# A change to a kernel

A Trainium2 kernel in raw Bass. Each change is traced through the code before it is run; then its result is given, and at the end why.

## The inputs

From the reference program:

~~~python
kernel_name = 'mk_adaln_d2_jaxref_r8_2a34aa'
~~~

The reference program's inputs, by name, type and shape:

~~~text
L0_attn_x: float32 [4, 512, 128]
L0_attn_W_qkv: float32 [128, 384]
L0_attn_W_out: float32 [128, 128]
L0_ffn_w_router: float32 [128, 8]
L0_ffn_w1: float32 [8, 128, 512]
L0_ffn_b1: float32 [8, 512]
L0_ffn_w2: float32 [8, 512, 128]
L0_ffn_b2: float32 [8, 128]
L0_c: float32 [4, 128]
L0_wmod: float32 [128, 768]
L1_attn_Wqkv: float32 [128, 384]
L1_attn_Wproj: float32 [128, 128]
L1_attn_lambda_q1: float32 [64]
L1_attn_lambda_k1: float32 [64]
L1_attn_lambda_q2: float32 [64]
L1_attn_lambda_k2: float32 [64]
L1_ffn_gate_w: float32 [8, 128]
L1_ffn_w1: float32 [8, 448, 128]
L1_ffn_w2: float32 [8, 128, 448]
L1_ffn_w3: float32 [8, 448, 128]
L1_c: float32 [4, 128]
L1_wmod: float32 [128, 768]
~~~

## The kernel

This version passes the check below. Parts that the changes do not touch are left out, as marked.

~~~python
import math
from contextlib import ExitStack
import numpy as np
import concourse.bass as bass
from concourse import mybir
F32 = mybir.dt.float32
BF16 = mybir.dt.bfloat16
I32 = mybir.dt.int32
F16 = mybir.dt.float16
ALU = mybir.AluOpType
ACT = mybir.ActivationFunctionType
AX = mybir.AxisListType
P = 128
B, T, D = 4, 512, 128
NI = T // P
NT = B * NI
H0, HD = 16, 8
E = 8
# ... lines 19 to 29 left out
    def link(self, ins):
        self.step(ins)
        self.wait()
# ... lines 33 to 48 left out
    return tok.astype(np.float32), np.stack(feat, axis=1).astype(np.float32)
AHEAD = 4
YR = 3
def most_tiles(choices):
    return (B * T * choices + E * (P - 1)) // P
TABLE = 16 + P
class Norm:
    def __init__(self, nc, sb, name, xn, buf, semaphore):
# ... lines 57 to 62 left out
        self.var_ready, self.rstd_ready, self.line_ready, self.xn_ready = (
            semaphore(name + n) for n in ("var_ready", "rstd_ready", "line_ready", "xn_ready"))
    def variances(self, ch, b):
# ... lines 66 to 71 left out
        self.nc.vector.tensor_scalar(self.veps[:, b * NI:(b + 1) * NI], self.mv[:, b * NI:(b + 1) * NI, 1], EPS, None,
                                     ALU.add).then_inc(self.var_ready, 1)
    def deviations(self, gp, b):
        gp.wait_ge(self.var_ready, b + 1)
        self.nc.gpsimd.tensor_tensor(self.rstd[:, b * NI:(b + 1) * NI], self.veps[:, b * NI:(b + 1) * NI],
                                     self.minus_half[:, 0:NI], ALU.pow).then_inc(self.rstd_ready, 1)
    def lines(self, ve, b):
        ve.wait_ge(self.rstd_ready, b + 1)
        self.nc.vector.scalar_tensor_tensor(self.line[:, b * NI:(b + 1) * NI], self.mv[:, b * NI:(b + 1) * NI, 0], -1.0,
                                            self.rstd[:, b * NI:(b + 1) * NI], ALU.mult, ALU.mult).then_inc(self.line_ready, 1)
# ... lines 82 to 87 left out
HALF = 2 * NI
class Router:
    ROWS_T, BACK, LOGITS, RANKS, SLOTS = 2, 3, (1, 7), (4, 5), 6
    def __init__(self, nc, dram, sb, ps, layer, xn, h_t, enter):
        self.nc, self.dram, self.sb, self.ps, self.layer = nc, dram, sb, ps, layer
        self.K = K = layer + 1
        self.S = S = most_tiles(K)
        def buf(name, shape, dt=F32):
            return enter(nc.sbuf_tensor(f"r_{name}{layer}", shape, dt))
        def semaphore(name):
            return taken(nc, sb, f"r_{name}{layer}")
        self.norm = Norm(nc, sb, "", xn, buf, semaphore)
# ... lines 100 to 109 left out
        self.chosen = buf("chosen", [P, K, NT, E], BF16)
        self.both = buf("both", [P, NT, E], BF16)
        self.member = self.both[:] if K == 2 else self.chosen[:, 0]
        self.own = buf("own", [P, K, NT, E])
        self.pos_f = buf("pos_f", [P, K, NT])
        self.pos = buf("pos", [P, K, NT], I32)
        self.slot = buf("slot", [P, 2, K, NT], I32)
# ... lines 117 to 121 left out
        self.tile_of = buf("tile_of", [P, K, NT])
        self.in_place = buf("in_place", [P, K, NT, P], F16)
        self.in_tile = buf("in_tile", [P, K, NT, S], F16)
        self.rows = buf("rows", [P, K, NT, S], F16)
        self.past = buf("past", [1, S, E])
        self.eid_f = buf("eid_f", [1, S])
        self.eid = buf("eid", [1, S], I32)
# ... lines 129 to 135 stand in the diff
             "ranks_mm", "one_hot_ready", "slots_mm", "rows_ready", "weight_ready"))
    def shared_tail(self, ve):
        norm, nc = self.norm, self.nc
        for t in range(NT - 2, NT):
            last = nc.vector.tensor_scalar(self.xn[:, t, :], self.sb["x"][:, t, :], norm.mv[:, t, 0:1], norm.rstd[:, t:t + 1],
                                           ALU.subtract, ALU.mult)
        last.then_inc(self.tail_ready, 1)
    def choose(self, ve, ch, half):
# ... lines 144 to 152 left out
        for k in range(self.K):
            if k:
                ch.link(nc.vector.scalar_tensor_tensor(self.rest[:, t], self.chosen[:, 0, t], MASKED, self.shifted[:, t],
                                                       ALU.mult, ALU.add))
# ... lines 157 to 159 left out
            ch.link(nc.vector.scalar_tensor_tensor(self.first[:, t], left[:, t], 0.0, falling, ALU.is_ge, ALU.mult))
            ch.link(nc.vector.tensor_reduce(self.lead[:, t], self.first[:, t], AX.X, ALU.max))
            picked = nc.vector.tensor_tensor(self.chosen[:, k, t], self.first[:, t], wide(self.lead[:, t]), ALU.is_equal)
            if self.K == 1:
# ... lines 164 to 166 left out
        if self.K == 2:
            nc.vector.tensor_tensor(self.both[:, t], self.chosen[:, 0, t], self.chosen[:, 1, t], ALU.add
                                    ).then_inc(self.member_ready, 1)
    def places(self, ve, ch, half):
        nc, t, K = self.nc, slice(half * HALF, (half + 1) * HALF), self.K
# ... lines 172 to 174 left out
        for k in range(K):
            ch.step(nc.vector.tensor_tensor(self.own[:, k, t], rank, self.chosen[:, k, t], ALU.mult))
        ch.wait()
        ch.link(nc.vector.tensor_reduce(self.pos_f[:, :, t], self.own[:, :, t], AX.X, ALU.add))
        ch.link(nc.vector.tensor_copy(self.pos[:, :, t], self.pos_f[:, :, t]))
        ch.step(nc.vector.tensor_scalar(self.slot[:, 0, :, t], self.pos[:, :, t], 7, None, ALU.logical_shift_right))
        ch.link(nc.vector.tensor_scalar(self.slot[:, 1, :, t], self.pos[:, :, t], P - 1, None, ALU.bitwise_and))
        numbers = self.sb["table"][:, 16:16 + P]
        for k in range(K):
            ch.step(nc.vector.tensor_tensor(self.in_place[:, k, t], numbers.unsqueeze(1).to_broadcast([P, HALF, P]),
                                            self.slot[:, 1, k, t].unsqueeze(2).to_broadcast([P, HALF, P]), ALU.is_equal))
    def bases(self, ve, ch):
        nc, table = self.nc, self.sb["table"]
        ve.wait_ge(self.ranks_mm, 2)
        count = self.ps[:, self.RANKS[1], HALF * E:(HALF + 1) * E]
        ch.step(nc.vector.memset(self.ones_e[:], 1.0))
        ch.link(nc.vector.tensor_tensor(self.more[:], count.unsqueeze(2).to_broadcast([P, E, 16]),
                                        table[:, 0:16].unsqueeze(1).to_broadcast([P, E, 16]), ALU.is_gt))
        ch.link(nc.vector.tensor_reduce(self.tiles[:], self.more[:], AX.X, ALU.add))
        ch.link(nc.vector.tensor_tensor_scan(self.upto[:], self.ones_e[:], self.tiles[:], 0.0, ALU.mult, ALU.add))
        ch.link(nc.vector.tensor_tensor(self.base[:], self.upto[:], self.tiles[:], ALU.subtract))
    def one_hots(self, ve, ch):
        nc, K, S = self.nc, self.K, self.S
        numbers = self.sb["table"][:, 16:16 + S]
        base = self.base[:].unsqueeze(1).to_broadcast([P, K * NT, E])
        ch.link(nc.vector.tensor_tensor(self.own[:].rearrange("p k t e -> p (k t) e"),
                                        self.chosen[:].rearrange("p k t e -> p (k t) e"), base, ALU.mult))
        ch.link(nc.vector.tensor_reduce(self.tile_of[:], self.own[:], AX.X, ALU.add))
        ch.link(nc.vector.tensor_tensor(self.tile_of[:], self.tile_of[:], self.slot[:, 0], ALU.add))
        ch.link(nc.vector.tensor_tensor(self.in_tile[:].rearrange("p k t s -> p (k t) s"),
                                        numbers.unsqueeze(1).to_broadcast([P, K * NT, S]),
                                        self.tile_of[:].rearrange("p k t -> p (k t)").unsqueeze(2).to_broadcast([P, K * NT, S]),
                                        ALU.is_equal))
        for k in range(K):
            last = nc.vector.tensor_tensor(self.rows[:, k], self.in_tile[:, k],
                                           self.sb["tokens"][:].unsqueeze(2).to_broadcast([P, NT, S]), ALU.mult)
            if k + 1 < K:
                ch.step(last)
        last.then_inc(self.one_hot_ready, 1)
    def experts_of(self, ve, ch):
        nc, S = self.nc, self.S
        ch.link(nc.vector.tensor_tensor(self.past[:], self.sb["table"][0:1, 16:16 + S].unsqueeze(2).to_broadcast([1, S, E]),
                                        self.upto[0:1, :].unsqueeze(1).to_broadcast([1, S, E]), ALU.is_ge))
        ch.link(nc.vector.tensor_reduce(self.eid_f[:], self.past[:], AX.X, ALU.add))
        ch.link(nc.vector.tensor_scalar(self.eid[:], self.eid_f[:], float(E - 1), None, ALU.min))
    def sources(self, ve, ch):
        nc, K, S = self.nc, self.K, self.S
        ve.wait_ge(self.slots_mm, 1)
        slots = self.ps[:, self.SLOTS, 0:K * S].rearrange("p (k s) -> p k s", k=K)
        found = slots[:, 0]
        if K == 2:
            ch.step(nc.vector.tensor_copy(self.found[:], slots[:, 0]))
            ch.wait()
# ... lines 228 to 237 stand in the diff
        ve.wait_ge(self.rows_ready, 1)
    def normalise(self, ac, b):
        if b < B - 1:
            self.norm.normalise(ac, b)
            return
# ... lines 243 to 252 left out
    def rows_back(self, ac, b):
        ac.wait_ge(self.back_mm, b + 1)
        self.nc.scalar.copy(self.h[:, b * NI:(b + 1) * NI, :].rearrange("p i d -> p (i d)"), self.ps[:, self.back_bank(b), :]
                            ).then_inc(self.h_ready, 1)
    def weights(self, ac):
        ac.wait_ge(self.member_ready, 2)
        if self.K == 1:
# ... lines 260 to 282 left out
    def back(self, pe, b):
# ... lines 284 to 309 left out
    def slots(self, pe):
        nc, S = self.nc, self.S
# ... lines 312 to 322 left out
def phase_first(nc, dram, sb, ps, router, q_buffers):
    x_sb, PS, mod_t, gates, ident = sb["x"], ps, sb["mod_t"], sb["gates"], sb["ident"]
    with ExitStack() as ctx:
        def buf(name, shape, dt=F32):
            return ctx.enter_context(nc.sbuf_tensor(name, shape, dt))
        def semaphore(name):
# ... lines 329 to 359 left out
        norm = Norm(nc, sb, "n_", xn, buf, semaphore)
# ... lines 361 to 402 left out
        def _(gp):
            nc.gpsimd.memset(v_one[:, :, :, D:], 1.0).then_inc(ones_ready, 1)
            nc.gpsimd.memset(sb["minus_half"][:], -0.5).then_inc(pool, 1)
            gp.wait_ge(pool, 1)
            def rotate(b):
                gp.wait_ge(q_prod, 2 * b + 2)
                nc.gpsimd.tensor_tensor(qr[:, b, :], qc[:, b, :], qs[:, b, :], ALU.add).then_inc(q_rot, 1)
                gp.wait_ge(k_prod, 2 * b + 2)
                to, straight, crossed = (w[:, b].rearrange("p i (h d) -> p (i h) d", d=HD) for w in (kr, kc, ks))
                for low in (slice(0, HD // 2), slice(HD // 2, HD)):
                    other = slice(HD // 2 - low.start, HD - low.start)
                    nc.gpsimd.tensor_tensor(to[:, :, low], straight[:, :, low], crossed[:, :, other], ALU.add).then_inc(k_rot, 1)
            def gate_weights(b):
                gp.wait_ge(spread_ready, b + 1)
                nc.gpsimd.tensor_tensor(wo_b[:, b, :], wo[:], gates[:, b, 0, 0, :], ALU.mult).then_inc(wo_ready, 1)
# ... lines 418 to 421 left out
            gp.wait_ge(attn_in, 2 * 16)
# ... lines 423 to 432 left out
        def _(ve):
            ch = Chain(ve, dve)
            def columns(layer, bank):
                raw = PS[:, bank, 0:16].rearrange("p (n a b) -> p n a b", n=2, a=2)
                ch.step(nc.vector.tensor_copy(mod_t[:, layer, :, 0, :], raw[:, :, 0, :]))
                nc.vector.tensor_scalar(mod_t[:, layer, :, 1, :], raw[:, :, 1, :], 1.0, None, ALU.add).then_inc(modt_ready, 1)
            def gate_rows():
# ... lines 440 to 447 left out
                nc.vector.scalar_tensor_tensor(gate_c[:], gabs[:], 0.25, gsign[:], ALU.max, ALU.mult).then_inc(gates_ready, 1)
            def rope(b):
                ve.wait_ge(q_mm, b + 1)
                nc.vector.tensor_tensor(qc[:, b, :], PS[:, 0, :], rope_f[:, 0, :], ALU.mult).then_inc(q_prod, 1)
                nc.vector.tensor_tensor(qs[:, b, :], PS[:, 1, :], rope_f[:, 1, :], ALU.mult).then_inc(q_prod, 1)
                ve.wait_ge(k_mm, b + 1)
                for n, dst in enumerate((kc, ks)):
                    nc.vector.tensor_tensor(
                        dst[:, b].rearrange("p i (h d) -> p i h d", d=HD),
                        kv_of[:, :, 0:D].rearrange("p i (h d) -> p i h d", d=HD),
                        rope_t[:, n].unsqueeze(2).to_broadcast([P, NI, H0, HD]), ALU.mult).then_inc(k_prod, 1)
            def features(b):
                ve.wait_ge(k_exp, b + 1)
                nc.vector.scalar_tensor_tensor(k_feat[:, b], kr[:, b], 0.0, ke[:, b], ALU.max, ALU.add).then_inc(kf_ready, 1)
                ve.wait_ge(q_exp, b + 1)
                nc.vector.scalar_tensor_tensor(q_feat[:, b], qr[:, b], 0.0, qe[:, b], ALU.max, ALU.add).then_inc(qf_ready, 1)
            def blocks(b):
                ve.wait_ge(kv_mm, b + 1)
                nc.vector.tensor_tensor(bd[:, b, :], PS[:, 7, 0:D + H0], bdmask[:], ALU.mult).then_inc(bd_ready, 1)
            def outputs(b):
# ... lines 468 to 470 left out
                nc.vector.tensor_tensor(o[:, b].rearrange("p i (h d) -> p i h d", d=HD),
                                        nd_of[:, :, 0:D].rearrange("p i (h d) -> p i h d", d=HD),
                                        rden[:, b].unsqueeze(3).to_broadcast([P, NI, H0, HD]), ALU.mult).then_inc(o_ready, 1)
            def residual(b):
                ve.wait_ge(out_mm, b + 1)
                xb = x_sb[:, b * NI:(b + 1) * NI, :]
                nc.vector.tensor_tensor(xb, xb, PS[:, 0, :].rearrange("p (i d) -> p i d", d=D), ALU.add).then_inc(x_ready, 1)
# ... lines 478 to 605 left out
        def _(pe):
# ... lines 607 to 725 left out
            router.back(pe, 1)
# ... lines 727 to 729 left out
            router.back(pe, 2)
# ... lines 731 to 734 left out
            router.back(pe, 3)
            router.slots(pe)
            tensor(pe)
def experts_programs(nc, dram, sb, ps, layer, router, ctx):
    K = layer + 1
    F = (F0, F1)[layer]
    FC = F // 4
    S = most_tiles(K)
    x_sb, PS, ident = sb["x"], ps, sb["ident"]
    eid, source, home = router.eid, router.source, router.home
    h_rows, back_rows = dram["h_rows"], dram["back_rows"]
    L = f"{layer}"
    def buf(name, shape, dt=F32):
        return ctx.enter_context(nc.sbuf_tensor(name + L, shape, dt))
    def semaphore(name):
        return taken(nc, sb, name + L)
    gate = buf("f_gate", [P, K, NT]) if layer else sb["gate0"]
# ... lines 752 to 757 left out
    y = [buf(f"f_y{q}_", [P, D]) for q in range(YR)]
    if layer:
        back = buf("f_back", [P, NT, K, D])
# ... lines 761 to 763 left out
    hg_in = [semaphore(f"f_hg_in{q}_") for q in range(AHEAD)]
    y_out = [semaphore(f"f_y_out{q}_") for q in range(YR)]
    eid_ready = semaphore("f_eid_ready")
    (hgt_mm, hgt_ready, low_mm, up_mm, low_ready, hid_ready, down_mm, y_ready, sil_ready, x_ready, out_done
     ) = (semaphore("f_" + n) for n in (
         "hgt_mm", "hgt_ready", "low_mm", "up_mm", "low_ready", "hid_ready", "down_mm", "y_ready", "sil_ready",
         "x_ready", "out_done"))
    w_a, w_b = semaphore("f_w_a"), semaphore("f_w_b")
    sb["y_out"] = [(y_out[q], 16 * ((S - 1 - q) // YR + 1)) for q in range(YR)]
    back_in = [semaphore(f"f_back_in{b}_") for b in range(B)] if layer else None
    def w_first(e):
        w = sb["w_up"][layer][0][:, bass.ds(e, 1), :].rearrange("p a f -> p (a f)")
        return w if layer else w[:, 0:F // 2]
    def w_second(e):
# ... lines 778 to 784 stand in the diff
            for half in range(2):
                sp.dma_start(sb["w_down"][1][0:F1 // 4, half * (E // 2):(half + 1) * (E // 2)],
                             dram["w2_1"][:, half * (E // 2):(half + 1) * (E // 2)]).then_inc(loaded, 16)
            router.rows_out(sp)
            for q in range(YR):
                sp.wait_ge(y_out[q], 16 * ((S - 1 - q) // YR + 1))
            for b in range(B):
                sp.dma_start(back[:, b * NI:(b + 1) * NI, :, :],
                             back_rows[b * T * K:(b + 1) * T * K, :].rearrange("(p i k) d -> p i k d", p=P, k=K)
                             ).then_inc(back_in[b], 16)
# ... lines 795 to 799 left out
    def gpsimd(gp):
        if layer:
            for b in range(B):
                router.norm.deviations(gp, b)
        def gather(s):
            if s >= AHEAD:
                gp.wait_ge(hgt_mm, s - AHEAD + 1)
            nc.gpsimd.indirect_dma_start(
                out=hg[s % AHEAD][:], out_offset=None, in_=h_rows[:, :],
                in_offset=bass.IndirectOffsetOnAxis(ap=source[:, s:s + 1], axis=0)).then_inc(hg_in[s % AHEAD], 16)
        def scatter(s):
            gp.wait_ge(y_ready, s + 1)
            nc.gpsimd.indirect_dma_start(
                out=back_rows[:, :], out_offset=bass.IndirectOffsetOnAxis(ap=home[:, s:s + 1], axis=0),
                in_=y[s % YR][:], in_offset=None).then_inc(y_out[s % YR], 16)
        gp.wait_ge(router.h_out, 16 * B)
        gp.wait_ge(router.rows_ready, 1)
        for s in range(AHEAD):
            gather(s)
# ... lines 819 to 829 stand in the diff
        ch = Chain(ve, dve)
        if layer:
            router.norm.variances(ch, 0)
            router.norm.variances(ch, 1)
            router.norm.lines(ve, 0)
            router.norm.variances(ch, 2)
# ... lines 836 to 849 left out
        def gates():
            ve.wait_ge(router.weight_ready, 1)
            if K == 1:
                ch.link(nc.vector.tensor_reduce(total[:], router.weight[:], AX.X, ALU.add))
                ch.link(nc.vector.reciprocal(gate[:, 0, :], total[:]))
            else:
                ch.link(nc.vector.tensor_scalar(total[:], router.weight[:, :, 0], 1.0, None, ALU.add))
                ch.link(nc.vector.reciprocal(total[:], total[:]))
                ch.link(nc.vector.tensor_tensor(gate[:, 1, :], total[:], router.weight[:, :, 0], ALU.mult))
# ... lines 859 to 865 left out
        def hidden(s, e):
# ... lines 867 to 872 left out
            if layer:
                nc.vector.tensor_tensor(hidt[q][0:FC], PS[0:FC, 5 + 2 * q, :].rearrange("p (c n) -> p c n", c=4),
                                        sil[q][0:FC], ALU.mult).then_inc(hid_ready, 1)
            else:
                for c in range(2, 4):
                    last = nc.vector.tensor_scalar(hidt[q][:, c, :], PS[:, 5 + 2 * q, (c - 2) * P:(c - 1) * P],
                                                   sb["b1"][:, bass.ds(e, 1), c], 0.0, ALU.add, ALU.max)
                last.then_inc(hid_ready, 1)
        def result(s, e):
            ve.wait_ge(down_mm, s + 1)
            if s >= YR:
                ve.wait_ge(y_out[s % YR], 16 * (s // YR))
            if layer:
                nc.vector.tensor_copy(y[s % YR][:], PS[:, 2 + s % 2, 0:D]).then_inc(y_ready, 1)
            else:
                bias = sb["b2"][:, bass.ds(e, 1), :].rearrange("p a d -> p (a d)")
                nc.vector.tensor_tensor(y[s % YR][:], PS[:, 2 + s % 2, 0:D], bias, ALU.add).then_inc(y_ready, 1)
        ve.wait_ge(sb["experts_in"][layer], 16 * sb["experts_loads"][layer])
        before, e = None, expert(0)
# ... lines 892 to 902 left out
        for b in range(B if layer else 0):
            ve.wait_ge(back_in[b], 16)
# ... lines 905 to 912 left out
            nc.vector.tensor_tensor(xb, xb, ub, ALU.add).then_inc(x_ready, 1)
        if layer:
            ve.wait_ge(x_ready, B)
    def scalar(ac):
# ... lines 917 to 968 left out
        if K == 2:
            ac.wait_ge(gate_ready, 1)
            for b in range(B):
                ac.wait_ge(back_in[b], 16)
# ... lines 973 to 975 left out
    def tensor(pe):
# ... lines 977 to 1011 left out
        def down(s, e):
# ... lines 1013 to 1016 left out
            if s >= 2:
                pe.wait_ge(y_ready, s - 1)
# ... lines 1019 to 1026 left out
        before = None
# ... lines 1028 to 1050 left out
CQ, CK = 2 * D // HD, D // 2 // HD
# ... lines 1052 to 1058 left out
RING = 4
# ... lines 1060 to 1067 left out
VR = 3
def phase_attention1(nc, dram, sb, ps):
    x_sb, mod_t, gates, PS, ident = sb["x"], sb["mod_t"], sb["gates"], ps, sb["ident"]
    with ExitStack() as ctx:
        def buf(name, shape, dt=F32):
            return ctx.enter_context(nc.sbuf_tensor("a_" + name, shape, dt))
        def semaphore(name):
# ... lines 1075 to 1094 left out
        rest = [buf(f"rest{q}_", [P, 3, T]) for q in range(2)]
        v_sb = [buf(f"v_sb{q}_", [P, NI, D // 2]) for q in range(2)]
        q_u = [buf(f"q_u{r}_", [ROWS + PARTS, 2, CQ, JH, TH], BF16) for r in range(RING)]
        k_u = [buf(f"k_u{r}_", [ROWS, CK, 2 * TG], BF16) for r in range(RING)]
        k_x = [buf(f"k_x{r}_", [96, T], BF16) for r in range(RING)]
        v_g = [buf(f"v_g{r}_", [P, NQ, 32]) for r in range(VR)]
# ... lines 1101 to 1104 left out
        o_sb = [buf(f"o_sb{r}_", [P, T]) for r in range(2)]
        o_b = [buf(f"o_b{r}_", [P, 2, T]) for r in range(2)]
        l_b = [buf(f"l_b{r}_", [P, KVH, TH]) for r in range(2)]
        r_b = buf("r_b", [P, KVH, TH])
        r_w = [buf(f"r_w{q}_", [P, 2, T]) for q in range(2)]
        at = [buf(f"at{b}_", [P, T]) for b in range(B)]
        dve = semaphore("dve")
        w_in, lam_in, wproj_ready = (semaphore(n) for n in ("w_in", "lam_in", "wproj_ready"))
        back_in = [semaphore(f"back_in{b}_") for b in range(B)]
        moved_ready, tail_ready, lo0_ready = (semaphore(n) for n in ("moved_ready", "tail_ready", "lo0_ready"))
        norm = Norm(nc, sb, "", xn, buf, semaphore)
# ... lines 1116 to 1119 left out
        stage_in = [semaphore(f"stage_in{r}_") for r in range(RING)]
        lam_sum, lam_exp, lam_mm, coef_ready, fills = (semaphore(n) for n in (
            "lam_sum", "lam_exp", "lam_mm", "coef_ready", "fills"))
# ... lines 1123 to 1126 left out
        v_in = [semaphore(f"v_in{r}_") for r in range(VR)]
# ... lines 1128 to 1133 left out
        y_mm, y_ready, z_mm, upd_ready = (semaphore(n) for n in ("y_mm", "y_ready", "z_mm", "upd_ready"))
        areas = ((P, slice(0, 2)), (D // 2, slice(2, 3)))
        back = [at[b][:].rearrange("p (i d) -> p i d", i=NI) for b in range(B)]
# ... lines 1137 to 1143 left out
        def y_t(b):
            return xn[:, b * NI:(b + 1) * NI, :]
        block = ctx.enter_context(nc.Block())
        @block.sync
        def _(sp):
            sp.dma_start(wqk[:], dram["wqkv1"]).then_inc(w_in, 16)
# ... lines 1150 to 1160 stand in the diff
                    ready, of = (lo_ready, b - 1) if b else (lo0_ready, 0)
                sp.wait_ge(ready, 2 * of + 1)
                for half in range(2):
                    sp.dma_start(dram["q_parts"][b, n, :, :, :, half * 16:(half + 1) * 16, :].rearrange("d u g c t -> c d (u g) t"),
                                 part[b % 2][:, n, half, :].rearrange("f (u t) -> f u t", t=TG)).then_inc(parts_out[b], 16)
                sp.wait_ge(ready, 2 * of + 2)
# ... lines 1167 to 1171 left out
            def stage(u):
                b, n, r = u // PER_B, u % PER_B, u % RING
                sp.wait_ge(parts_out[b], 16 * PARTS_DMAS)
                if u >= RING:
                    g = 2 * (u - RING) + 1
                    sp.wait_ge(score_mm, NE * (g + 1))
                    sp.wait_ge(cut_done, g + 1)
                sp.dma_start(q_u[r][0:ROWS].rearrange("r g c j t -> r (g c j t)"),
                             dram["q_parts"][b, :, :, n].rearrange("a d g c t -> (a d) (g c t)").unsqueeze(1)
                             .to_broadcast([PARTS * HD, PARTS, CQ * 2 * TG])).then_inc(stage_in[r], 16)
                for a in range(PARTS):
                    rows = slice(a * PARTS * HD, (a + 1) * PARTS * HD)
                    sp.dma_start(k_u[r][rows].rearrange("r c t -> r (c t)"),
# ... lines 1185 to 1190 stand in the diff
                    sp.wait_ge(pv_mm, NQ * (g - VR + 1))
                sp.dma_start(v_g[g % VR][:, :, 0:HD], v_src[g]).then_inc(v_in[g % VR], 16)
            def maxima_out(g):
                sp.wait_ge(mparts_ready, g + 1)
                if g >= 2:
                    sp.wait_ge(max_in[g % 2], 16 * (g // 2))
                sp.dma_start(dram["m_rows"][g % 2].rearrange("a p t -> p a t"), max_p[g % 2][:]).then_inc(max_out[g % 2], 16)
            def maxima_in(g):
                sp.wait_ge(max_out[g % 2], 16 * loads(g))
                sp.dma_start(q_u[g // 2 % RING][ROWS:ROWS + PARTS, g % 2].rearrange("a c j t -> a (c j t)"),
                             dram["m_rows"][g % 2].rearrange("a p t -> a (p t)")).then_inc(max_in[g % 2], 16)
            def gather_sums(b):
                count = heads(b)
                for r in range(2):
                    sp.wait_ge(o_out[r], 16 * (KVH // 2 * b + count // 2))
                rows = dram["o_rows"][b * KVH:b * KVH + count].rearrange("n (h a r) f -> n h a r f", h=2, a=2)
                for j in range(JH):
                    sp.dma_start(l_b[b % 2][32 * j:32 * (j + 1), 0:count],
                                 rows[:, j // 2, j % 2, HD, :].rearrange("n (c t) -> c n t", t=TH)).then_inc(l_in, 16)
            def gather_outputs(b):
                count = heads(b)
                if b >= 2:
                    sp.wait_ge(at_ready, b - 1)
                rows = dram["o_rows"][b * KVH:b * KVH + count].rearrange("n (h a r) f -> n h a r f", h=2, a=2)
                for n in range(2):
                    sp.dma_start(o_b[b % 2][0:2 * HD * count, n, :], rows[:, :, n, 0:HD, :].rearrange("n h d f -> (n h) d f")
# ... lines 1217 to 1220 left out
            def factors_in(b):
# ... lines 1222 to 1224 left out
                for n in range(2):
                    sp.dma_start(r_w[b % 2][0:2 * HD * heads(b), n, :],
                                 dram["r_rows"][b, 0:heads(b)].rearrange("g (h a) c t -> a (g h) (c t)", a=2)[n]
                                 .unsqueeze(1).to_broadcast([2 * heads(b), HD, T])).then_inc(r_in, 16)
# ... lines 1229 to 1239 left out
            for g in range(GROUPS):
                if g + 1 < GROUPS:
                    maxima_in(g + 1)
                if g % 2 == 0 and g // 2 + RING - 1 < UNITS:
                    stage(g // 2 + RING - 1)
# ... lines 1245 to 1267 left out
        def _(gp):
            def lowest(b):
                q = b % 2
                for n, (rows, at_) in enumerate(areas):
                    gp.wait_ge(mid_ready, 2 * b + n + 1)
                    nc.gpsimd.tensor_tensor(part[q][0:rows, 2, at_], rest[q][0:rows, at_], part[q][0:rows, 1, at_],
                                            ALU.subtract).then_inc(lo_ready, 1)
            def cut_out(g):
                r = g // 2 % RING
                if g % 2 == 0:
                    gp.wait_ge(stage_in[r], 16 * STAGE_DMAS * (g // 2 // RING + 1))
                if g >= RING:
                    gp.wait_ge(score_mm, NE * (g - RING + 1))
                nc.gpsimd.tensor_scalar(k_x[g % RING][0:ROWS, :].rearrange("r (t c) -> r t c", c=CK),
                                        k_u[r][:, :, g % 2 * TG:(g % 2 + 1) * TG].rearrange("r c t -> r t c"),
                                        1.0, 1.0, ALU.mult, ALU.mult).then_inc(cut_done, 1)
            def split_maxima(g):
                q = g % 2
                gp.wait_ge(max_done, NA * (g + 1))
                if g >= 2:
                    gp.wait_ge(max_out[q], 16 * (g // 2))
                nc.gpsimd.tensor_copy(max_p[q][:, 0, :], neg_max[q][:]).then_inc(max_step, 1)
                gp.wait_ge(max_step, 3 * g + 1)
                nc.gpsimd.tensor_tensor(max_rest[:], neg_max[q][:], max_p[q][:, 0, :], ALU.subtract).then_inc(max_step, 1)
                gp.wait_ge(max_step, 3 * g + 2)
                nc.gpsimd.tensor_copy(max_p[q][:, 1, :], max_rest[:]).then_inc(max_step, 1)
                gp.wait_ge(max_step, 3 * g + 3)
                nc.gpsimd.tensor_tensor(max_p[q][:, 2, :], max_rest[:], max_p[q][:, 1, :], ALU.subtract).then_inc(mparts_ready, 1)
            def causal(g, kb):
                gp.wait_ge(exp_done, NE * g + FIRST[kb] // 2 + 1)
                block_p = prob[g % 2][:, FIRST[kb]].rearrange("p j t c -> p j (t c)")
                nc.gpsimd.affine_select(out=block_p, in_=block_p, pattern=[[0, JH], [1, P]], compare_op=ALU.is_ge, fill=0.0,
                                        base=0, channel_multiplier=-1).then_inc(masked, 1)
            def weighted(b, n):
                gp.wait_ge(o_in, 32 * (b + 1))
                gp.wait_ge(r_in, 32 * (b + 1))
                nc.gpsimd.tensor_tensor(o_b[b % 2][:, n, :], o_b[b % 2][:, n, :], r_w[b % 2][:, n, :], ALU.mult).then_inc(n_mul, 1)
# ... lines 1305 to 1320 stand in the diff
            split_maxima(0)
            lowest(2)
            split_maxima(1)
            for g in range(GROUPS):
                causal(g, 0)
                if g + 2 < GROUPS:
# ... lines 1327 to 1332 left out
                if g == 2:
                    gp.wait_ge(w_in, 2 * 16)
                    for b in range(B):
                        nc.gpsimd.tensor_tensor(wproj_b[:, b, :], wproj[:], gates[:, b, 1, 0, :], ALU.mult).then_inc(wproj_ready, 1)
# ... lines 1337 to 1342 left out
            gp.wait_ge(at_ready, B - 1)
        @block.vector
        def _(ve):
            ch = Chain(ve, dve)
            def remainders(b):
                q = b % 2
                if b == 2:
                    ve.wait_ge(lo0_ready, 2)
                if b == 3:
                    ve.wait_ge(lo_ready, 2)
                for n, (rows, at_) in enumerate(areas):
                    ve.wait_ge(hi_ready, 2 * b + n + 1)
# ... lines 1355 to 1361 stand in the diff
                                                           gates[:, b, 0, 1, :], ALU.mult, ALU.mult))
            def added(b):
                ch.wait()
                xb = x_sb[:, b * NI:(b + 1) * NI, :]
                nc.vector.tensor_tensor(xb, xb, moved[b], ALU.add).then_inc(moved_ready, 1)
                ve.wait_ge(moved_ready, b + 1)
                norm.variances(ch, b)
            def shared_rows():
                for t in (2, 3):
                    last = nc.vector.tensor_scalar(xn[:, t, :], x_sb[:, t, :], norm.mv[:, t, 0:1], norm.rstd[:, t:t + 1],
                                                   ALU.subtract, ALU.mult)
# ... lines 1373 to 1378 left out
            def coefficients():
# ... lines 1380 to 1382 left out
                for j in range(JH):
                    rows = slice(32 * j, 32 * (j + 1))
                    if j % 2:
                        nc.vector.tensor_scalar(coef_p[rows], coef[rows, 0:1], LAMBDA_INIT, -(1.0 - LAMBDA_INIT),
                                                ALU.add, ALU.mult).then_inc(coef_ready, 1)
# ... lines 1388 to 1390 left out
                ch.link(nc.vector.tensor_scalar(coef_t[:, 1:JH:2], coef[:, 0:1].to_broadcast([P, 2]), LAMBDA_INIT,
                                                -(1.0 - LAMBDA_INIT), ALU.add, ALU.mult))
            def maximum(g, a):
# ... lines 1394 to 1397 left out
                for n, t in enumerate(MAX_GRANULES[a]):
                    width = 32 * (t + 1)
                    found = PS[:, a % 3, off:off + width].rearrange("p (c t) -> p c t", c=CK)
                    last = nc.vector.tensor_tensor_reduce(
                        out=found, in0=found,
                        in1=mask[:, :, TG - 4 * (t + 1):], scale=-1.0, scalar=-MASKED, op0=ALU.add, op1=ALU.min,
# ... lines 1404 to 1406 left out
            def factors(b):
# ... lines 1408 to 1410 left out
                count = heads(b)
                ch.link(nc.vector.reciprocal(r_b[:, 0:count], l_b[b % 2][:, 0:count]))
                nc.vector.tensor_scalar(r_b[:, 0:count], r_b[:, 0:count], coef_p[:], None, ALU.mult).then_inc(r_ready, 1)
            def late(n):
# ... lines 1415 to 1422 left out
                nc.vector.tensor_tensor(late_a[:, :, n], pair[:, :, :, 0, :], pair[:, :, :, 1, :], ALU.add).then_inc(late_ready, 1)
            def last_batch():
# ... lines 1425 to 1431 left out
                nc.vector.tensor_tensor(at[b][rows, :], o_b[b % 2][rows, 0, :], o_b[b % 2][rows, 1, :], ALU.add).then_inc(at_ready, 1)
# ... lines 1433 to 1448 left out
            nc.vector.tensor_reduce(lsum[:], lprod[:], AX.X, ALU.add).then_inc(lam_sum, 1)
# ... lines 1450 to 1459 left out
            def residual(b):
                ve.wait_ge(z_mm, b + 1)
                xb = x_sb[:, b * NI:(b + 1) * NI, :]
                nc.vector.tensor_tensor(xb, xb, PS[:, 2, :].rearrange("p (i d) -> p i d", i=NI), ALU.add).then_inc(upd_ready, 1)
# ... lines 1464 to 1486 left out
        def _(ac):
# ... lines 1488 to 1529 left out
            def copy_rows(b):
                ac.wait_ge(y_mm, b + 1)
                nc.scalar.copy(y_t(b), PS[:, 1, :].rearrange("p (i d) -> p i d", i=NI)).then_inc(y_ready, 1)
# ... lines 1533 to 1570 left out
        def _(pe):
# ... lines 1572 to 1597 left out
            def max_scores(g, a):
                r = g // 2 % RING
                if a == 0 and g % 2 == 0:
                    pe.wait_ge(stage_in[r], 16 * STAGE_DMAS * (g // 2 // RING + 1))
# ... lines 1602 to 1622 left out
            def values(g, kb):
                pe.wait_ge(masked, NQ * g + kb + 1)
                pe.wait_ge(exp_done, NE * g + (FIRST[kb] + NQ - kb - 1) // 2 + 1)
                if kb == 0:
                    pe.wait_ge(v_in[g % VR], 16 * (g // VR + 1))
# ... lines 1628 to 1653 left out
            pe.wait_ge(fills, RING + 2 * VR)
# ... lines 1655 to 1669 left out
            def first_projection(b):
                pe.wait_ge(at_ready, b + 1)
                if b >= 1:
                    pe.wait_ge(y_ready, b)
# ... lines 1674 to 1679 left out
            def second_projection(b):
                pe.wait_ge(y_ready, b + 1)
# ... lines 1682 to 1730 left out
def build(nc, dram):
    with ExitStack() as ctx:
        def keep(name, shape, dt=F32):
            return ctx.enter_context(nc.sbuf_tensor(name, shape, dt))
        sb = {
            "x": keep("x_sb", [P, NT, D]),
            "gates": keep("gates", [P, B, 2, 2, D]),
            "mod_t": keep("mod_t", [P, 2, 2, 2, B]),
            "ident": keep("ident", [P, P]),
            "minus_half": keep("minus_half", [P, NI]),
            "gate0": keep("gate0", [P, 1, NT]),
        }
        sb["taken"], sb["earlier"] = [], []
        sb["falling"] = keep("falling", [P, E])
        sb["table"] = keep("table", [P, TABLE])
        squares = keep("squares", [P, 2, P], BF16)
        sb["squares"] = squares
        for n, name in enumerate(("below", "ones")):
# ... lines 1749 to 1754 stand in the diff
        ps = ctx.enter_context(nc.psum_tensor("banks", [P, 8, 512], F32))
        sb["w_up"], sb["w_down"] = [None, None], [None, None]
        with ExitStack() as inner:
            def now(name, shape):
                return inner.enter_context(nc.sbuf_tensor(name, shape, F32))
            sb["w_up"][0] = [now("w1_0", [P, E, F0])]
            sb["w_down"][0] = now("w2_0", [P, E, 4, D])
            sb["b1"], sb["b2"] = now("b1_0", [P, E, 4]), now("b2_0", [P, E, D])
            qc, qs = now("qc", [P, B, T]), now("qs", [P, B, T])
# ... lines 1764 to 1768 left out
        with ExitStack() as inner:
# ... lines 1770 to 1773 left out
            router = Router(nc, dram, sb, ps, 1, now("xn_1", [P, NT, D]), now("ht_1", [P, B, T]), inner.enter_context)
            phase_experts(nc, dram, sb, ps, 1, router)
def layouts(inputs):
# ... lines 1777 to 1782 left out
    bdmask = np.concatenate([head[:, None] == head[None, :], head[:, None] == np.arange(H0)[None, :]], axis=1)
    out = {
        "x": a["L0_attn_x"],
        "c_t": np.stack([a["L0_c"].T, a["L1_c"].T], axis=1),
        "wmod": np.stack([a["L0_wmod"], a["L1_wmod"]], axis=1),
        "wq": np.stack([wq, wq[:, perm]], axis=1),
        "wkv": np.concatenate([wk, wv], axis=1),
# ... lines 1790 to 1797 left out
    out["tokens"] = 1.0 + np.arange(B * T, dtype=np.float32).reshape(B, P, NI).transpose(1, 0, 2).reshape(P, NT)
    spare = 2 * B * T + np.arange(most_tiles(2) * P, dtype=np.float32).reshape(-1, P).T
    out["spares"] = np.stack([spare + 1, spare + 2], axis=1).astype(np.float32)
    out["sel"] = np.repeat(np.eye(B, dtype=np.float32)[:, :, None], P, axis=2)
# ... lines 1802 to 1805 left out
    out["squares"] = np.stack([above, np.ones((P, P))], axis=1).astype(np.float32)
    out["router"] = np.stack([a["L0_ffn_w_router"], a["L1_ffn_gate_w"].T], axis=1)
# ... lines 1808 to 1822 left out
def kernel(**inputs):
# ... lines 1824 to 1827 left out
    dram = {k: nc.dram_tensor(f"in_{k}", v.shape, mybir.dt.from_np(v.dtype), kind="ExternalInput").ap()
            for k, v in arrays.items()}
    for k, shape in SCRATCH.items():
        dram[k] = nc.dram_tensor(f"scratch_{k}", shape, BF16 if k in SPLIT else F32).ap()
    dram["out"] = nc.dram_tensor("out", (B, T, D), F32, kind="ExternalOutput").ap()
# ... lines 1833 to 1835 left out
~~~

## The check

Each version is built for the chip and then run in the instruction-level simulator with its race detector on. The run must end, and the outputs must be finite and agree with the reference within bounds. A version can fail by a data race, a semaphore race, a deadlock, NaN or inf, wrong values, a read of memory that it has not written, or a refusal by the build. The simulator fills memory that was never written with NaN and refuses most reads of bytes that still belong to an earlier tile. The race detector takes semaphore waits and drains, with what follows from them, as order. Queue order serves between TensorE's matmuls and transposes, except in the row-tile case below; on another engine it does not order a compute instruction's write after an earlier compute instruction's read, whatever the distance. It also counts as data races, when nothing orders them, two engines on one PSUM bank and 32-partition quadrant, reads included; two matmuls from different row tiles of one tiling mode into one bank and quadrant; and two Pool instructions in which different Q7 cores both read or both write the same 16 partitions, the cores being counted from each operand's start partition. A wait on an engine's compute instruction covers its earlier compute instructions. Most reads of SBUF or PSUM bytes last written under another tensor's name are refused, padding included.

## Change 1, to the kernel above

~~~diff
--- before.py
+++ after.py
@@ -129,7 +129,7 @@
         self.found = buf("found", [P, S])
         self.free = buf("free", [P, S])
         self.source = buf("source", [P, S], I32)
-        self.home = buf("home", [P, S], I32)
+        self.home = buf("home", [P, S], I32) if K == 2 else sb["home0"]
         (self.tail_ready, self.ht_mm, self.ht_ready, self.logits_mm, self.back_mm, self.h_ready, self.h_out, self.member_ready,
          self.ranks_mm, self.one_hot_ready, self.slots_mm, self.rows_ready, self.weight_ready) = (semaphore(n) for n in (
              "tail_ready", "ht_mm", "ht_ready", "logits_mm", "back_mm", "h_ready", "h_out", "member_ready",
@@ -228,10 +228,11 @@
             ch.link(nc.vector.tensor_tensor(self.found[:], self.found[:], slots[:, 1], ALU.add))
             found = self.found[:]
         nc.vector.tensor_scalar(self.source[:], found, -1.0, 0.0, ALU.add, ALU.max).then_inc(self.rows_ready, 1)
-        ch.link(nc.vector.scalar_tensor_tensor(self.free[:], found, 0.0, self.sb["spares"][:, self.layer, 0:S], ALU.is_equal, ALU.mult))
         if K == 1:
-            ch.link(nc.vector.scalar_tensor_tensor(self.home[:], found, -1.0, self.free[:], ALU.add, ALU.add))
+            ch.link(nc.vector.scalar_tensor_tensor(self.home[:], self.tile_of[:, 0], float(P), self.slot[:, 1, 0], ALU.mult, ALU.add))
         else:
+            ch.link(nc.vector.scalar_tensor_tensor(self.free[:], found, 0.0, self.sb["spares"][:, self.layer, 0:S], ALU.is_equal,
+                                                   ALU.mult))
             ch.link(nc.vector.scalar_tensor_tensor(self.free[:], slots[:, 1], 0.0, self.free[:], ALU.is_gt, ALU.add))
             ch.link(nc.vector.scalar_tensor_tensor(self.free[:], found, 2.0, self.free[:], ALU.mult, ALU.add))
             ch.link(nc.vector.tensor_scalar(self.home[:], self.free[:], -2.0, None, ALU.add))
@@ -778,7 +779,11 @@
         w = sb["w_up"][layer][-1][:, bass.ds(e, 1), :].rearrange("p a f -> p (a f)")
         return w if layer else w[:, F // 2:]
     def sync(sp):
-        if layer:
+        if not layer:
+            for s in range(S):
+                sp.wait_ge(y_ready, s + 1)
+                sp.dma_start(back_rows[s * P:(s + 1) * P, :], y[s % YR][:]).then_inc(y_out[s % YR], 16)
+        else:
             loaded = sb["experts_in"][layer]
             for dst, name in zip(sb["w_up"][1], ("w1_1", "w3_1")):
                 sp.dma_start(dst[:], dram[name]).then_inc(loaded, 16)
@@ -819,11 +824,12 @@
         for s in range(S):
             if s + AHEAD < S:
                 gather(s + AHEAD)
-            if s >= 2:
+            if layer and s >= 2:
                 scatter(s - 2)
-        scatter(S - 2)
-        scatter(S - 1)
-        if not layer:
+        if layer:
+            scatter(S - 2)
+            scatter(S - 1)
+        else:
             nc.clear_and_free_semaphores(sb["earlier"])
             sb["earlier"] = []
     def vector(ve):
@@ -1150,11 +1156,6 @@
             sp.dma_start(wproj[:], dram["wproj"]).then_inc(w_in, 16)
             sp.dma_start(lams[:], dram["lams"]).then_inc(lam_in, 16)
             sp.dma_start(mask[:], dram["amask"]).then_inc(lam_in, 16)
-            for landed, count in sb["y_out"]:
-                sp.wait_ge(landed, count)
-            for b in range(B):
-                sp.dma_start(back[b], dram["back_rows"][b * T:(b + 1) * T, :].rearrange("(p i) d -> p i d", i=NI)
-                             ).then_inc(back_in[b], 16)
             def write_part(b, n):
                 ready, of = (hi_ready, mid_ready, lo_ready)[n], b
                 if n == PARTS - 1:
@@ -1185,6 +1186,8 @@
                                  dram["k_parts"][b, :, :, n].rearrange("a d c t -> d a (c t)")).then_inc(stage_in[r], 16)
             v_src = dram["v_rows"].rearrange("b t (c d) -> (b t c) d", d=HD).rearrange("(g k p) d -> g p k d", k=NQ, p=P)
             def values(g):
+                if g == 0:
+                    sp.wait_ge(fills, RING + 2 * VR)
                 if g % KVH == 0:
                     sp.wait_ge(parts_out[g // KVH], 16 * PARTS_DMAS)
                 if g >= VR:
@@ -1305,16 +1308,31 @@
             def difference(b):
                 gp.wait_ge(n_mul, 2 * (b + 1))
                 nc.gpsimd.tensor_tensor(at[b][:], o_b[b % 2][:, 0, :], o_b[b % 2][:, 1, :], ALU.add).then_inc(at_ready, 1)
+            def rows_back(b):
+                for i in range(NI):
+                    t = b * NI + i
+                    nc.gpsimd.indirect_dma_start(
+                        out=back[b][:, i, :], out_offset=None, in_=dram["back_rows"][0:most_tiles(1) * P, :],
+                        in_offset=bass.IndirectOffsetOnAxis(ap=sb["home0"][:, t:t + 1], axis=0)).then_inc(back_in[b], 16)
             for r in range(RING):
                 nc.gpsimd.memset(k_x[r][64:96, :], 1.0).then_inc(fills, 1)
             gp.wait_ge(fills, RING)
+            for landed, count in sb["y_out"]:
+                gp.wait_ge(landed, count)
+            rows_back(0)
+            rows_back(1)
+            norm.deviations(gp, 0)
+            rows_back(2)
+            norm.deviations(gp, 1)
+            rows_back(3)
+            norm.deviations(gp, 2)
+            norm.deviations(gp, 3)
+            gp.wait_ge(norm.rstd_ready, B)
             for r in range(VR):
                 nc.gpsimd.memset(v_g[r][:], 0.0).then_inc(fills, 1)
                 gp.wait_ge(fills, RING + 2 * r + 1)
                 nc.gpsimd.memset(v_g[r][:, :, HD:HD + 1], 1.0).then_inc(fills, 1)
             gp.wait_ge(fills, RING + 2 * VR)
-            for b in range(B):
-                norm.deviations(gp, b)
             lowest(1)
             cut_out(0)
             cut_out(1)
@@ -1355,7 +1373,7 @@
                     nc.vector.tensor_tensor(rest[q][0:rows, at_], PS[0:rows, 3 + at_.start:3 + at_.stop, :],
                                             part[q][0:rows, 0, at_], ALU.subtract).then_inc(rest_ready, 1)
             def scaled_rows(b):
-                ve.wait_ge(back_in[b], 16)
+                ve.wait_ge(back_in[b], 16 * NI)
                 for i in range(NI):
                     t = b * NI + i
                     ch.step(nc.vector.scalar_tensor_tensor(moved[b][:, i, :], back[b][:, i, :], sb["gate0"][:, 0, t:t + 1],
@@ -1749,6 +1767,7 @@
             sb[name] = squares[:, n, :]
         sb["router"] = keep("router", [P, 2, E])
         sb["tokens"] = keep("tokens", [P, NT])
+        sb["home0"] = keep("home0", [P, NT], I32)
         sb["spares"] = keep("spares", [P, 2, most_tiles(2)])
         sb["experts_in"] = [ctx.enter_context(nc.semaphore(f"experts_in{n}")) for n in range(2)]
         sb["experts_loads"] = [4, 4]
~~~

### Trace

**Step 1. The hunks in order.**
- Router init: for K == 1, `self.home` becomes `sb["home0"]`, [P, NT] = [128, 16] I32.
- `sources`: layer 0 writes home from `tile_of` and `slot`. The `free` line moves into the K == 2 branch.
- Experts `sync`, layer 0: 23 plain DMAs from `y` to `back_rows`, waiting on `y_ready` and raising `y_out`.
- Experts `gpsimd`, layer 0: no scatters. The clear of `sb["earlier"]` now follows the gathers.
- Attention `sync`: the `y_out` waits and four `back` loads are removed.
- `values(0)`: a wait `fills >= RING + 2 * VR` = 10.
- Attention gpsimd: `y_out` waits, 16 indirect gathers into `back[b]`, interleaved `deviations`, and a wait on `rstd_ready`. The `v_g` memsets come later.
- `scaled_rows`: the wait rises from 16 to 16 * NI = 64.
- Build: `home0` is kept, 64 bytes per partition.

**Step 2. Shapes and values of home0.** `most_tiles(1)` = (2048 + 1016) // 128 = 23 and `most_tiles(2)` = 5112 // 128 = 39. `self.tile_of[:, 0]` is [128, 16], and so are `self.slot[:, 1, 0]` and `home0`. The operation gives tile_of * 128 + slot. In `one_hots`, tile_of is the expert's base tile plus `slot[:, 0]`, which is position >> 7. `slot[:, 1]` is position & 127. So home0 is the sorted row, at most 22 * 128 + 127 = 2943. These are exact fp32 integers. All operands are in SBUF and start at partition 0, which is legal on VectorE.

**Step 3. Are tile_of and slot complete when home0 reads them?** Both `tile_of` writes use `ch.link`, which steps and then waits. `slot[:, 1]` is written through `ch.link` in `places`. The new home write is also a link. Nothing stale is read. The removed `free` write had its only K == 1 reader in the old home line, and layer 1 keeps the same expressions in the same order.

**Step 4. Does row s * 128 + p hold the right token?** The slots result puts a token at partition `slot[:, 1]` and column `tile_of`. The gather takes `source[:, s:s + 1]` and the result goes to `y[s % YR]`. The new DMA writes `back_rows[s * P:(s + 1) * P, :]`. Tile 0 fills rows 0..127, tile 11 fills 1408..1535 and tile 22 fills 2816..2943. Every row within `[0:2944]` is written, including padding rows. `out["tokens"]` puts token b*512 + p*4 + i at [p, b*4+i]. The new gather uses t = b * NI + i into `back[b][:, i, :]`, the same token order as the removed "(p i) d -> p i d". The values agree.

**Step 5. The y ring with SP as issuer.** SP waits for `y_ready >= s + 1`, then issues. `result(3)` waits for `y_out[0] >= 16`, and `result(22)` waits for `y_out[1] >= 112`: ring slot 1 holds tiles 1, 4, ..., 19, seven DMAs. The final counts are (22)//3+1 = 8, (21)//3+1 = 8 and (20)//3+1 = 7, together 23. Only one DMA per `y_out` semaphore is in flight at a time. The Trainium skill's DMA page says only the full increment means landed data, and these waits require it.

**Step 6. Is layer 0's sync called at all?** The call is in left-out lines. The earlier body had an explicit `if layer:` guard, and nothing printed shows the call missing. No failure can be drawn here.

**Step 7. The earlier clear.** Before, Pool passed `y_ready >= 23` before the clear. Now its last wait is the one in `gather(22)`: `hgt_mm >= 19`. What `sb["earlier"]` holds is left out. PE reaches tile 18's transposes only after its own first-phase program, and `down(s)` waits for `y_ready >= s - 1`, so Vector is already in its expert loop. Pool itself waited for `h_out`, so SP's row writes have been issued. A wait inside the expert loop on one of the cleared names would race, but no printed line shows such a name in that list.

**Step 8. Removed SP waits on y_out and the stale y memory.** Pool now waits on all three before `rows_back(0)`. SP's later DMAs need `hi_ready` or `parts_out`, which follow the normalised rows. Those need `back_in[0] >= 64`, raised by Pool's DMAs issued after the `y_out` waits. The `k_x` memset preceded any wait on Pool before as well, and its address relative to `y` is not printed. Its place in Pool's stream is unchanged.

**Step 9. Gather legality and ordering.** The indirect DMA is on GpSimd with [128, 1] I32 offsets, a DRAM source and an SBUF destination. That is the form `gather(s)` already uses. home0 is written by Vector in the first phase's block and read in another block under the same name. Layer 1 uses its own `home` buffer, so nothing overwrites home0. Four DMAs raise `back_in[b]` by 64 in total, and the only printed waiter requires exactly 64, so partial completion cannot pass. `at[b]` is rewritten by `difference(b)` only after Vector consumed `back[b]` and everything downstream.

**Step 10. v_g memset against the v_g load.** Formerly the memsets preceded `deviations`, so SP's load followed through the data chain. Now they follow it, and that chain no longer orders them. `values(0)` closes this with `sp.wait_ge(fills, RING + 2 * VR)`: 4 + 6 = 10, all six `v_g` fills. PE also waits for 10.

**Step 11. Can the later fills deadlock?** `fills` beyond 4 now needs `rstd_ready >= 4`, hence `variances` of batch 3 on Vector, hence `back_in[3] >= 64`. Pool issues `rows_back(3)` before `deviations(gp, 2)`, having waited only for var_ready 1 and 2, which need batches 0 and 1 already gathered. That part advances. SP blocks in `values(0)` until then. `values(0)` itself needs `parts_out[0]`, so batch 0's parts are already sent. A cycle would need Vector, ahead of `added(3)`, to need a later SP action. `remainders(3)` needs `lo_ready` 2 from `lowest(1)`, which already followed all deviations in the passing code, so it must come after `added(3)`.

**Step 12. The same question for PE.** `pe.wait_ge(fills, RING + 2 * VR)` is unchanged but now depends on Vector's batch 3. If Vector did `remainders(0)` before `added(3)` and PE's projection came after this wait, the two would lock. Vector's call order and PE's preceding calls are left out. This remains the main open risk, and no printed line establishes the cycle.

**Step 13. Space.** The kept tensor adds 64 bytes per partition, and layer 0 gives back a 92-byte one. The growth is small and the total cannot be formed.

**Step 14. Weighing.** Indices, counts and ring order close. The riskiest new access is the SP load of `v_g` against the delayed memsets, closed by `sp.wait_ge(fills, RING + 2 * VR)`. The remaining doubts are a lock through PE's `fills` wait and the earlier clear, both in unseen lines. The forecast is that the version should pass.

Verdict before the run: it passes the check (chance of passing: 73 in 100).

### Result

The version passed the check.

## Why change 1 passed

A near version failed with a data race:

~~~text
RaceCondition: Serialization hazard (Pool instruction with Q7 core 4 writing SBUF partitions 64-79 then Pool instruction with Q7 core 0 writing SBUF partitions 64-79): the earlier instruction is Pool instruction #73 and engine Pool is only synchronized with Pool instructions through #68 when the current instruction issues; two Q7 cores both reading, or both writing, the same 16 SBUF partitions at the same time can corrupt data and hang the Pool engine (seen on trn2 hardware). Make the Pool engine wait for the earlier instruction's completion before it issues the current one.
Earlier instruction:
[cut]
~~~

From that version to this one:

~~~diff
--- before.py
+++ after.py
@@ -1187,4 +1187,6 @@
             v_src = dram["v_rows"].rearrange("b t (c d) -> (b t c) d", d=HD).rearrange("(g k p) d -> g p k d", k=NQ, p=P)
             def values(g):
+                if g == 0:
+                    sp.wait_ge(fills, RING + 2 * VR)
                 if g % KVH == 0:
                     sp.wait_ge(parts_out[g // KVH], 16 * PARTS_DMAS)
@@ -1311,6 +1313,9 @@
                     t = b * NI + i
                     nc.gpsimd.indirect_dma_start(
-                        out=back[b][:, i, :], out_offset=None, in_=dram["back_rows"][:, :],
+                        out=back[b][:, i, :], out_offset=None, in_=dram["back_rows"][0:most_tiles(1) * P, :],
                         in_offset=bass.IndirectOffsetOnAxis(ap=sb["home0"][:, t:t + 1], axis=0)).then_inc(back_in[b], 16)
+            for r in range(RING):
+                nc.gpsimd.memset(k_x[r][64:96, :], 1.0).then_inc(fills, 1)
+            gp.wait_ge(fills, RING)
             for landed, count in sb["y_out"]:
                 gp.wait_ge(landed, count)
@@ -1322,7 +1327,6 @@
             rows_back(3)
             norm.deviations(gp, 2)
-            for r in range(RING):
-                nc.gpsimd.memset(k_x[r][64:96, :], 1.0).then_inc(fills, 1)
-            gp.wait_ge(fills, RING)
+            norm.deviations(gp, 3)
+            gp.wait_ge(norm.rstd_ready, B)
             for r in range(VR):
                 nc.gpsimd.memset(v_g[r][:], 0.0).then_inc(fills, 1)
@@ -1330,5 +1334,4 @@
                 nc.gpsimd.memset(v_g[r][:, :, HD:HD + 1], 1.0).then_inc(fills, 1)
             gp.wait_ge(fills, RING + 2 * VR)
-            norm.deviations(gp, B - 1)
             lowest(1)
             cut_out(0)
~~~

The fragile place is Pool's order around the `k_x` fills. `nc.gpsimd.memset(k_x[r][64:96, :], 1.0)` starts at partition 64, so Q7 core 0 writes partitions 64-79. `norm.deviations` writes `rstd` from partition 0, so core 4 writes 64-79. Nothing in Pool's queue holds one core back for another. The Trainium skill's GPSIMD page says consecutive Pool instructions are no barrier between cores; the rule against two cores both writing the same 16 partitions comes from the message.

In the near version the `k_x` fills came directly after `norm.deviations(gp, 2)`, with no wait on it. The message fits: core 4 writes, then core 0 writes, with Pool synchronized only through #68. #73 is likely that `deviations(gp, 2)`: `deviations(gp, 1)` as #68 plus the four gathers of `rows_back(3)` leads to #73.

The passing version, like the starting kernel, puts the fills first in the block, and `gp.wait_ge(fills, RING)` closes them before any compute instruction that starts at partition 0. The `v_g` memsets after `deviations` start at partition 0 too, so each core keeps its own partitions. The later `v_g` fills are ordered before SP's load by `sp.wait_ge(fills, RING + 2 * VR)`; no run isolates that line.

On a chip. No chip run of this version is shown, and a pass in the simulator leaves that open.

The trace in hindsight. Step 10 decided the SP side: 4 + 6 = 10 fills before the first `v_g` load. Step 8 recorded that the `k_x` memset's "place in Pool's stream is unchanged", which is the protecting fact, but used it only for stale memory. No step compared Q7 cores for the start at partition 64 against the starts at 0, although interleaved `deviations` made that the nearest risk; the pass was reached without closing it. Steps 6, 7, 11 and 12 rested in part on left-out lines. The pass settles, for the simulator, that layer 0's `sync` runs, that the earlier clear does not race, and that PE's `fills` wait does not lock.

To carry over. When a change reorders Pool compute instructions, compare the start partitions of neighbours: where they differ and both write the same 16 partitions through different Q7 cores, look for a Pool wait on the earlier instruction's completion.
